# A change to a kernel

A Trainium2 kernel in Tile for eight cores. Each change is traced through the code before it is run; then its result is given, and at the end why.

## The inputs

From the reference program:

~~~python
kernel_name = 'mk_rec_standalone_d1_rec_9885f0'
~~~

The reference program's inputs, by name, type and shape, before any split over the cores:

~~~text
r_inputs: bfloat16 [4096, 201, 64]
L0_rec_att_bn_gamma: bfloat16 [192]
L0_rec_att_bn_beta: bfloat16 [192]
L0_rec_att_bn_mean: bfloat16 [192]
L0_rec_att_bn_var: bfloat16 [192]
L0_rec_att_W1: bfloat16 [192, 128]
L0_rec_att_b1: bfloat16 [128]
L0_rec_att_W2: bfloat16 [128, 64]
L0_rec_att_b2: bfloat16 [64]
L0_rec_att_W3: bfloat16 [64, 1]
L0_rec_att_b3: bfloat16 [1]
L0_rec_din_bn_gamma: bfloat16 [128]
L0_rec_din_bn_beta: bfloat16 [128]
L0_rec_din_bn_mean: bfloat16 [128]
L0_rec_din_bn_var: bfloat16 [128]
L0_rec_din_W1: bfloat16 [128, 200]
L0_rec_din_b1: bfloat16 [200]
L0_rec_din_W2: bfloat16 [200, 80]
L0_rec_din_b2: bfloat16 [80]
L0_rec_f_W: bfloat16 [80, 1]
L0_rec_f_b: bfloat16 [1]
~~~

## The kernel

This version passes the check below. Lines that stand in the diff are not repeated here, as marked.

~~~python
from contextlib import ExitStack
import concourse.tile as tile
from concourse import bass, mybir
from concourse import dve_ops
BF = mybir.dt.bfloat16
F32 = mybir.dt.float32
ALU = mybir.AluOpType
ACTF = mybir.ActivationFunctionType
ENG = mybir.EngineType
NB = 512
BLK = 32
NBLK = NB // BLK
SL = 50
IB = 25
NI = NBLK * IB
CH = 4
NCH = NI // CH
G = 2
# ... lines 19 to 24 stand in the diff
def col(v):
    return v.rearrange("(p o) -> p o", o=1)
def kernel(tc, ins, outs):
    nc = tc.nc
    x = ins["r_inputs"]
    P = {k[len("L0_rec_"):]: v for k, v in ins.items() if k != "r_inputs"}
    out = outs[0]
    with ExitStack() as es:
        es.enter_context(nc.allow_non_contiguous_dma(reason="small parameter vectors"))
        es.enter_context(nc.allow_low_precision(reason="bf16 activations"))
# ... lines 35 to 168 stand in the diff
                                    pattern=[[-4, 16]], channel_multiplier=1)
            nc.gpsimd.affine_select(out=m, in_=m, compare_op=ALU.is_ge, fill=0.0, base=3,
                                    pattern=[[4, 16]], channel_multiplier=-1)
        b2f = cst.tile([128, 1], F32, name="b2f")
# ... lines 173 to 215 stand in the diff
                k = i // IB
# ... lines 217 to 274 stand in the diff
                                in1=a[:].rearrange("p i r -> p (i r)").unsqueeze(2).to_broadcast([128, SL, 16]),
                                op=ALU.mult)
                mas[k] = m
# ... lines 278 to 362 stand in the diff
            inc = co.remote_dma_broadcast_einops(every[:], y[:], remote_sem=recv, repeat="R p f -> S p R f")
            co.wait_inc(recv, inc, acquire=[every[:]])
        nc.sync.dma_start(out=out[:, :].rearrange("(p f) o -> p (f o)", p=1), in_=every[:].rearrange("p r f -> p (r f)"))
~~~

## The check

Each version is built for the chip and then run in the instruction-level simulator with its race detector on. The run must end, and the outputs must be finite and agree with the reference within bounds. A version can fail by a data race, a semaphore race, a deadlock, NaN or inf, wrong values, a read of memory that it has not written, or a refusal by the build. The simulator fills memory that was never written with NaN and refuses most reads of bytes that still belong to an earlier tile. Tile gives a tile its slot at its first write; tiles of one tag take their slots in the order in which the code first writes them, while other ready work may be reordered; a deadlock over slots is found when the kernel is built.

## Change 1, to the kernel above

~~~diff
--- before.py
+++ after.py
@@ -19,6 +19,7 @@
 EPS = 0.001
 SLOPE = 0.0003
 XTB = 7
+SHARE = (1, 0, None)
 BIG = 3.4028234663852886e38
 def input_shard_spec():
     return {"r_inputs": (("core_a", "core_b", "hbm"), None, None)}
@@ -35,134 +36,131 @@
         cst = es.enter_context(tc.sbuf_pool(name="cst", bufs=1))
         xnp = es.enter_context(tc.sbuf_pool(name="xn", bufs=11))
         xtp = es.enter_context(tc.sbuf_pool(name="xt", bufs=XTB))
-        h1p = es.enter_context(tc.sbuf_pool(name="h1", bufs=5))
-        h2p = es.enter_context(tc.sbuf_pool(name="h2", bufs=4))
+        h1p = es.enter_context(tc.sbuf_pool(name="h1", bufs=6))
+        h2p = es.enter_context(tc.sbuf_pool(name="h2", bufs=5))
         aip = es.enter_context(tc.sbuf_pool(name="ai", bufs=2))
         map_ = es.enter_context(tc.sbuf_pool(name="ma", bufs=3))
         psp = es.enter_context(tc.psum_pool(name="psp", bufs=1))
-        p1 = psp.tile([128, 4, 512], F32, name="p1")
+        p1 = [psp.tile([128, 512], F32, name=f"p1{q}") for q in range(4)]
         p2 = psp.tile([128, 2, 512], F32, name="p2")
-        zw = psp.tile([128, 2, 512], F32, name="zw")
+        zw = [psp.tile([128, 512], F32, name=f"zw{r}") for r in range(2)]
+        es.enter_context(tc.manual_schedule(engines={ENG.PE, ENG.Activation, ENG.DVE, ENG.Pool}))
         xn, xt = [None] * NBLK, [None] * NBLK
         def xsrc(k):
             return x[k * BLK:(k + 1) * BLK, 0:200, :].rearrange("b (j s) d -> b j (s d)", j=4)
-        xt[0] = xtp.tile([128, IB, 128], BF, name="xt")
-        xn[0] = xnp.tile([128, SL * 64], BF, name="xn")
-        cuts = [0, 8, 16, 25]
-        for a, b in zip(cuts, cuts[1:]):
-            nc.sync.dma_start(out=xn[0][:, a * 128:b * 128], in_=xsrc(0)[:, :, a * 128:b * 128])
         def load(k):
             xn[k] = xnp.tile([128, SL * 64], BF, name="xn")
             nc.sync.dma_start(out=xn[k][:], in_=xsrc(k))
         def flip(k):
             xt[k] = xtp.tile([128, IB, 128], BF, name="xt")
             nc.sync.dma_start_transpose(out=xt[k][:], in_=xn[k][:])
-        vr = cst.tile([4, 192], BF, name="vr")
+        def row(v):
+            return v.rearrange("(o p) -> o p", o=1)
+        def twice(v):
+            return v.unsqueeze(0).to_broadcast([2] + list(v.shape))
+        cuts = [0, 8, 16, IB]
+        pieces = list(zip(cuts, cuts[1:]))
+        xn0 = [cst.tile([128, b - a, 128], BF, name=f"xn0{a}") for a, b in pieces]
+        xt0 = [cst.tile([128, b - a, 128], BF, name=f"xt0{a}") for a, b in pieces]
+        def load0(q):
+            a, b = pieces[q]
+            nc.sync.dma_start(out=xn0[q][:].rearrange("p i q -> p (i q)"), in_=xsrc(0)[:, :, a * 128:b * 128])
+        vgv = cst.tile([2, 192], BF, name="vgv")
+        vbm = cst.tile([2, 192], BF, name="vbm")
         w1 = cst.tile([128, 3, 128], BF, name="w1")
         news = cst.tile([128, 4, 64], BF, name="news")
-        nc.scalar.dma_start(out=vr[3:4, :], in_=P["att_bn_var"].rearrange("(o p) -> o p", o=1))
-        nc.gpsimd.dma_start(out=vr[0:1, :], in_=P["att_bn_gamma"].rearrange("(o p) -> o p", o=1))
-        nc.scalar.dma_start(out=w1[0:64], in_=P["att_W1"].rearrange("(c p) h -> p c h", p=64))
-        nc.gpsimd.dma_start(out=vr[1:2, :], in_=P["att_bn_beta"].rearrange("(o p) -> o p", o=1))
-        nc.scalar.dma_start(out=w1[64:128], in_=P["att_W1"].rearrange("(c p) h -> p c h", p=64))
-        nc.gpsimd.dma_start(out=vr[2:3, :], in_=P["att_bn_mean"].rearrange("(o p) -> o p", o=1))
+        b1 = cst.tile([65, 128], BF, name="b1")
+        nc.scalar.dma_start(out=vgv[1:2, :], in_=row(P["att_bn_var"]))
+        nc.gpsimd.dma_start(out=vgv[0:1, :], in_=row(P["att_bn_gamma"]))
+        load0(0)
+        for r in range(2):
+            nc.scalar.dma_start(out=w1[r * 64:(r + 1) * 64], in_=P["att_W1"].rearrange("(c p) h -> p c h", p=64))
+        nc.gpsimd.dma_start(out=vbm[0:1, :], in_=row(P["att_bn_beta"]))
+        nc.gpsimd.dma_start(out=vbm[1:2, :], in_=row(P["att_bn_mean"]))
+        load0(1)
         nc.scalar.dma_start(out=news[:], in_=x[:, 200, :].rearrange("(n p) d -> p n d", p=128))
+        load0(2)
         nc.scalar.preload_act_table_set("sigmoid_and_others")
-        load(1)
-        load(2)
-        b1 = cst.tile([128, 1], BF, name="b1")
-        nc.scalar.dma_start(out=b1[:], in_=col(P["att_b1"]))
-        w2 = cst.tile([128, 64], BF, name="w2")
-        nc.scalar.dma_start(out=w2[:], in_=P["att_W2"][:, :])
-        b2 = cst.tile([128, 1], BF, name="b2")
-        w3 = cst.tile([128, 1], BF, name="w3")
-        for r in range(2):
-            nc.scalar.dma_start(out=b2[r * 64:(r + 1) * 64, :], in_=col(P["att_b2"]))
-            nc.scalar.dma_start(out=w3[r * 64:(r + 1) * 64, :], in_=P["att_W3"][:, :])
-        b3 = cst.tile([128, 1], BF, name="b3")
-        nc.scalar.dma_start(out=b3[:], in_=P["att_b3"].rearrange("(o q) -> o q", o=1).to_broadcast([128, 1]))
-        flip(1)
-        for k in range(3, XTB):
+        for k in range(1, XTB):
             load(k)
-            flip(k - 1)
+            if k > 1:
+                flip(k - 1)
         ident = cst.tile([128, 128], BF, name="ident")
         nc.vector.memset(ident[:], 1.0)
         nc.gpsimd.affine_select(out=ident[:], in_=ident[:], compare_op=ALU.is_equal, fill=0.0, base=0,
                                 pattern=[[-1, 128]], channel_multiplier=1)
+        nc.gpsimd.dma_start(out=b1[64:65, :], in_=row(P["att_b1"]))
         half = cst.tile([128, 3], F32, name="half")
         nc.vector.memset(half[:], -0.5)
         mask = cst.tile([128, 16], BF, name="mask")
         nc.vector.memset(mask[:], 1.0)
-        for q, (a, b) in enumerate(zip(cuts, cuts[1:])):
-            for (c0, c1, bank, eng) in ((a, min(b, a + 8), q, q % 2), (a + 8, b, 3, 1)):
-                if c1 <= c0:
-                    continue
-                pt = p1[:, bank, :].bitcast(BF).rearrange("p (i q) -> p i q", q=128)
-                for i in range(c0, c1):
-                    nc.tensor.transpose(pt[:, i - c0, :], xn[0][:, i * 128:(i + 1) * 128], ident[:])
-                if eng:
-                    nc.scalar.copy(out=xt[0][:, c0:c1, :], in_=pt[:, 0:c1 - c0, :])
-                else:
-                    nc.vector.tensor_copy(out=xt[0][:, c0:c1, :], in_=pt[:, 0:c1 - c0, :])
-        pv = zw[:, 0, 0:64].bitcast(BF)
-        for c in range(3):
-            for r in range(2):
-                nc.tensor.transpose(pv[r * 64:(r + 1) * 64, 4 * c:4 * c + 4], vr[:, c * 64:(c + 1) * 64],
-                                    ident[0:4, 0:4])
+        newst = cst.tile([65, NB + BLK], BF, name="newst")
+        nc.vector.memset(newst[0:64, NB:NB + BLK], 0.0)
+        nc.vector.memset(newst[64:65, :], 1.0)
+        def flip0(q):
+            n = pieces[q][1] - pieces[q][0]
+            if q < 2:
+                pt = p1[2 + q][:].bitcast(BF).rearrange("p (i q) -> p i q", q=128)
+            else:
+                pt = p2[:].rearrange("p a f -> p (a f)").bitcast(BF).rearrange("p (i q) -> p i q", q=128)
+            for i in range(n):
+                nc.tensor.transpose(pt[:, i, :], xn0[q][:, i, :], ident[:])
+            (nc.vector.tensor_copy if q == 1 else nc.scalar.copy)(out=xt0[q][:], in_=pt[:, 0:n, :])
+        pv = zw[0][:, 0:64].bitcast(BF)
         av = cst.tile([128, 3, 4], F32, name="av")
-        nc.vector.tensor_copy(out=av[:], in_=pv[:, 0:12].rearrange("p (c q) -> p c q", q=4))
+        def columns(v, o):
+            for c in range(3):
+                for r in range(2):
+                    nc.tensor.transpose(pv[r * 64:(r + 1) * 64, 4 * c + o:4 * c + o + 2], v[:, c * 64:(c + 1) * 64],
+                                        ident[0:2, 0:2])
+            nc.vector.tensor_copy(out=av[:, :, o:o + 2],
+                                  in_=pv[:, 0:12].rearrange("p (c q) -> p c q", q=4)[:, :, o:o + 2])
+        columns(vgv, 0)
         ve = cst.tile([128, 3], F32, name="ve")
-        nc.vector.tensor_scalar(out=ve[:], in0=av[:, :, 3], scalar1=EPS, scalar2=None, op0=ALU.add)
-        sc = cst.tile([128, 3], F32, name="sc")
-        nc.gpsimd.tensor_tensor(out=sc[:], in0=ve[:], in1=half[:], op=ALU.pow)
-        nc.vector.tensor_mul(out=sc[:], in0=sc[:], in1=av[:, :, 0])
+        nc.vector.tensor_scalar(out=ve[:], in0=av[:, :, 1], scalar1=EPS, scalar2=None, op0=ALU.add)
+        rs_ = [cst.tile([128, 2], F32, name="rs0"), cst.tile([128, 1], F32, name="rs1")]
+        nc.gpsimd.tensor_tensor(out=rs_[0][:], in0=ve[:, 0:2], in1=half[:, 0:2], op=ALU.pow)
+        nc.gpsimd.tensor_tensor(out=rs_[1][:], in0=ve[:, 2:3], in1=half[:, 2:3], op=ALU.pow)
+        flip0(0)
+        wg = cst.tile([128, 3, 128], F32, name="wg")
+        for c in (1, 0):
+            nc.vector.tensor_scalar(out=wg[:, c, :], in0=w1[:, c, :], scalar1=av[:, c, 0:1], scalar2=None, op0=ALU.mult)
+        columns(vbm, 2)
         tb = cst.tile([128, 128], F32, name="tb")
-        nc.vector.tensor_scalar(out=tb[:], in0=w1[:, 1, :], scalar1=sc[:, 1:2], scalar2=None, op0=ALU.mult)
+        nc.vector.tensor_scalar(out=tb[:], in0=wg[:, 1, :], scalar1=rs_[0][:, 1:2], scalar2=None, op0=ALU.mult)
         aw = cst.tile([128, 128], BF, name="aw")
-        nc.vector.scalar_tensor_tensor(out=aw[:], in0=w1[:, 0, :], scalar=sc[:, 0:1], in1=tb[:], op0=ALU.mult, op1=ALU.subtract)
-        bw = cst.tile([64, 128], BF, name="bw")
-        nc.vector.scalar_tensor_tensor(out=bw[:], in0=w1[0:64, 2, :], scalar=sc[0:64, 2:3], in1=tb[0:64, :], op0=ALU.mult, op1=ALU.add)
-        sh = cst.tile([128, 3], F32, name="sh")
-        nc.vector.tensor_mul(out=sh[:], in0=sc[:], in1=av[:, :, 2])
-        nc.vector.tensor_sub(out=sh[:], in0=av[:, :, 1], in1=sh[:])
-        w1f = cst.tile([64, 3, 128], F32, name="w1f")
-        nc.gpsimd.tensor_copy(out=w1f[:], in_=w1[0:64])
-        newst = cst.tile([64, NB], BF, name="newst")
-        pn = p2[0:64, 0, 0:256].bitcast(BF)
-        for n in range(4):
-            nc.tensor.transpose(pn[:, n * 128:(n + 1) * 128], news[:, n, :], ident[:])
-        nc.vector.tensor_copy(out=newst[:], in_=pn)
-        pc0 = zw[:, 1, 0:1]
-        for c in range(3):
-            nc.tensor.matmul(pc0, w1f[:, c, :], sh[0:64, c:c + 1], start=c == 0, stop=c == 2)
-        const = cst.tile([128, 1], F32, name="const")
-        nc.vector.tensor_add(out=const[:], in0=pc0, in1=b1[:])
-        pc = p2[:, 1, :]
-        nc.tensor.matmul(pc, bw[:], newst[:], start=True, stop=True)
-        ccx = cst.tile([128, NBLK, BLK, 4], F32, name="ccx")
-        pcv = pc.rearrange("h (k b) -> h k b", b=BLK)
-        nc.vector.tensor_scalar(out=ccx[:, 0], in0=pcv[:, 0, :].unsqueeze(2).to_broadcast([128, BLK, 4]),
-                                scalar1=const[:, 0:1], scalar2=None, op0=ALU.add)
-        nc.scalar.activation(out=ccx[:, 1:].rearrange("h k b j -> h (k b) j"),
-                             in_=pc[:, BLK:].unsqueeze(2).to_broadcast([128, NB - BLK, 4]),
-                             func=ACTF.Identity, bias=const[:, 0:1])
-        chl = cst.tile([128, NBLK, 4, BLK], BF, name="chl")
-        ce = cst.tile([128, NBLK, 128], BF, name="ce")
-        for q, (a, b) in enumerate(((0, 1), (1, 8), (8, 16))):
-            v = nc.vector if q == 0 else nc.gpsimd
-            for r in range(2):
-                v.tensor_copy(out=chl[:, a:b, 2 * r, :], in_=ccx[:, a:b, :, 0])
-                v.tensor_sub(out=chl[:, a:b, 2 * r + 1, :], in0=ccx[:, a:b, :, 0], in1=chl[:, a:b, 2 * r, :])
-            pe_ = zw[:, q % 2, :].bitcast(BF).rearrange("p (k h) -> p k h", h=128)
-            for k in range(a, b):
-                nc.tensor.transpose(pe_[:, k - a, :], chl[:, k].rearrange("h a b -> h (a b)"), ident[:])
-            (nc.vector.tensor_copy if q == 0 else nc.scalar.copy)(out=ce[:, a:b, :], in_=pe_[:, 0:b - a, :])
-        i32 = cst.tile([128, 32], F32, name="i32")
-        nc.vector.tensor_reduce(out=i32[:], in_=ident[:].rearrange("p (q b) -> p b q", q=4), op=ALU.add,
-                                axis=mybir.AxisListType.X)
+        nc.vector.scalar_tensor_tensor(out=aw[:], in0=wg[:, 0, :], scalar=rs_[0][:, 0:1], in1=tb[:],
+                                       op0=ALU.mult, op1=ALU.subtract)
+        sc = cst.tile([64, 3], F32, name="sc")
+        nc.vector.tensor_mul(out=sc[:, 0:2], in0=rs_[0][0:64, :], in1=av[0:64, 0:2, 0])
+        nc.vector.tensor_mul(out=sc[:, 2:3], in0=rs_[1][0:64, :], in1=av[0:64, 2:3, 0])
+        bw = cst.tile([65, 128], BF, name="bw")
+        nc.vector.scalar_tensor_tensor(out=bw[0:64, :], in0=w1[0:64, 2, :], scalar=sc[:, 2:3], in1=tb[0:64, :],
+                                       op0=ALU.mult, op1=ALU.add)
+        sh = cst.tile([64, 3], F32, name="sh")
+        shb = cst.tile([64, 3], BF, name="shb")
+        nc.vector.tensor_mul(out=sh[:], in0=sc[:], in1=av[0:64, :, 3])
+        nc.vector.tensor_sub(out=shb[:], in0=av[0:64, :, 2], in1=sh[:])
+        i32 = cst.tile([128, 32], BF, name="i32")
+        nc.gpsimd.tensor_add(out=i32[:], in0=ident[:, 0:32], in1=ident[:, 64:96])
         ind = cst.tile([128, CH, 32, 4], BF, name="ind")
         for i in range(CH):
             nc.gpsimd.tensor_copy(out=ind[:, i, :, :], in_=i32[:].unsqueeze(2).to_broadcast([128, 32, 4]))
+        pn = zw[1][0:64, 0:256].bitcast(BF)
+        for n in range(4):
+            nc.tensor.transpose(pn[:, n * 128:(n + 1) * 128], news[:, n, :], ident[:])
+        nc.scalar.copy(out=newst[0:64, 0:NB], in_=pn)
+        flip0(1)
+        w2 = cst.tile([128, 64], BF, name="w2")
+        b2 = cst.tile([128, 1], BF, name="b2")
+        w3 = cst.tile([128, 1], BF, name="w3")
+        b3 = cst.tile([128, 1], BF, name="b3")
+        nc.gpsimd.dma_start(out=w2[:], in_=P["att_W2"][:, :])
+        for r in range(2):
+            nc.gpsimd.dma_start(out=b2[r * 64:(r + 1) * 64, :], in_=col(P["att_b2"]))
+        for r in range(2):
+            nc.gpsimd.dma_start(out=w3[r * 64:(r + 1) * 64, :], in_=P["att_W3"][:, :])
+        nc.gpsimd.dma_start(out=b3[:], in_=P["att_b3"].rearrange("(o q) -> o q", o=1).to_broadcast([128, 1]))
         for r in range(2):
             m = mask[r * 64:(r + 1) * 64, :]
             nc.gpsimd.affine_select(out=m, in_=m, compare_op=ALU.is_ge, fill=0.0, base=0,
@@ -173,43 +171,80 @@
         nc.gpsimd.tensor_copy(out=b2f[:], in_=b2[:])
         b3f = cst.tile([128, 1], F32, name="b3f")
         nc.gpsimd.tensor_copy(out=b3f[:], in_=b3[:])
+        CCG = ((0, 1), (1, 4), (4, 16))
+        ccx = [cst.tile([128, b - a, BLK * 4], F32, name=f"ccx{a}") for a, b in CCG]
+        ce = [cst.tile([128, 4, 128], BF, name=f"ce{q}") for q in range(4)]
+        pc = zw[0]
+        def cc_of(k):
+            q = [q for q, (a, b) in enumerate(CCG) if a <= k < b][0]
+            return ccx[q][:, k - CCG[q][0], :]
+        def batch_part():
+            for c in range(3):
+                nc.tensor.matmul(zw[1][64:65, 256:384], shb[:, c:c + 1], w1[0:64, c, :], start=c == 0, stop=c == 2)
+            nc.vector.tensor_add(out=bw[64:65, :], in0=zw[1][64:65, 256:384], in1=b1[64:65, :])
+            nc.tensor.matmul(pc[:], bw[:], newst[:, 0:NB], start=True, stop=True)
+            spread(0, nc.vector.tensor_copy)
+        def spread(q, copy):
+            a, b = CCG[q]
+            copy(out=ccx[q][:].rearrange("h k (b j) -> h (k b) j", j=4),
+                 in_=pc[:, a * BLK:b * BLK].unsqueeze(2).to_broadcast([128, (b - a) * BLK, 4]))
+        def by_rows(q, bank, copy):
+            for k in range(4 * q, 4 * q + 4):
+                for r in range(2):
+                    nc.tensor.matmul(bank[r * 64:(r + 1) * 64, (k - 4 * q) * 128:(k - 4 * q + 1) * 128],
+                                     newst[:, k * BLK:k * BLK + 64], bw[:], start=True, stop=True)
+            copy(out=ce[q][:].rearrange("p k h -> p (k h)"), in_=bank)
         dv = cst.tile([64, 4, 2], BF, name="dv")
-        for q, n in enumerate(("gamma", "beta", "mean", "var")):
-            nc.gpsimd.dma_start(out=dv[:, q, :], in_=P["din_bn_" + n].rearrange("(c p) -> p c", p=64))
         d1 = cst.tile([64, 2, 200], BF, name="d1")
-        nc.gpsimd.dma_start(out=d1[:], in_=P["din_W1"].rearrange("(c p) h -> p c h", p=64))
         db1 = cst.tile([1, 200], BF, name="db1")
-        nc.gpsimd.dma_start(out=db1[:], in_=P["din_b1"].rearrange("(o p) -> o p", o=1))
         d2 = cst.tile([100, 2, 80], BF, name="d2")
-        nc.gpsimd.dma_start(out=d2[:], in_=P["din_W2"].rearrange("(c p) h -> p c h", p=100))
         db2 = cst.tile([1, 80], BF, name="db2")
-        nc.gpsimd.dma_start(out=db2[:], in_=P["din_b2"].rearrange("(o p) -> o p", o=1))
         fw = cst.tile([80, 1], BF, name="fw")
-        nc.gpsimd.dma_start(out=fw[:], in_=P["f_W"][:, :])
         fb = cst.tile([1, 1], BF, name="fb")
-        nc.gpsimd.dma_start(out=fb[:], in_=col(P["f_b"]))
         dvv = cst.tile([64, 2], F32, name="dvv")
-        nc.gpsimd.tensor_scalar(out=dvv[:], in0=dv[:, 3, :], scalar1=EPS, scalar2=1.0, op0=ALU.add, op1=ALU.mult)
         dsc = cst.tile([64, 2], F32, name="dsc")
-        nc.gpsimd.tensor_tensor(out=dsc[:], in0=dvv[:], in1=half[0:64, 0:2], op=ALU.pow)
-        nc.gpsimd.tensor_mul(out=dsc[:], in0=dsc[:], in1=dv[:, 0, :])
         dsh = cst.tile([64, 2], F32, name="dsh")
-        nc.gpsimd.tensor_mul(out=dsh[:], in0=dsc[:], in1=dv[:, 2, :])
-        nc.gpsimd.tensor_sub(out=dsh[:], in0=dv[:, 1, :], in1=dsh[:])
         d1f = cst.tile([64, 2, 200], F32, name="d1f")
-        nc.gpsimd.tensor_copy(out=d1f[:], in_=d1[:])
         du = cst.tile([128, 200], BF, name="du")
         dn = cst.tile([64, 200], BF, name="dn")
-        nc.gpsimd.tensor_scalar(out=du[0:64, :], in0=d1[:, 0, :], scalar1=dsc[:, 0:1], scalar2=1.0, op0=ALU.mult, op1=ALU.mult)
-        nc.gpsimd.tensor_scalar(out=dn[:], in0=d1[:, 1, :], scalar1=dsc[:, 1:2], scalar2=1.0, op0=ALU.mult, op1=ALU.mult)
-        nc.gpsimd.dma_start(out=du[64:128, :], in_=du[0:64, :])
         ones = cst.tile([1, NB], BF, name="ones")
-        nc.gpsimd.memset(ones[:], 1.0)
         fbf = cst.tile([1, 1], F32, name="fbf")
-        nc.gpsimd.tensor_copy(out=fbf[:], in_=fb[:])
         bd1 = cst.tile([1, 200], BF, name="bd1")
+        def din_load():
+            for q, n in enumerate(("gamma", "beta", "mean", "var")):
+                nc.gpsimd.dma_start(out=dv[:, q, :], in_=P["din_bn_" + n].rearrange("(c p) -> p c", p=64))
+            nc.gpsimd.dma_start(out=d1[:], in_=P["din_W1"].rearrange("(c p) h -> p c h", p=64))
+            nc.gpsimd.dma_start(out=db1[:], in_=row(P["din_b1"]))
+            nc.gpsimd.dma_start(out=d2[:], in_=P["din_W2"].rearrange("(c p) h -> p c h", p=100))
+            nc.gpsimd.dma_start(out=db2[:], in_=row(P["din_b2"]))
+            nc.gpsimd.dma_start(out=fw[:], in_=P["f_W"][:, :])
+            nc.gpsimd.dma_start(out=fb[:], in_=col(P["f_b"]))
+        def din_fold():
+            nc.gpsimd.tensor_scalar(out=dvv[:], in0=dv[:, 3, :], scalar1=EPS, scalar2=1.0, op0=ALU.add, op1=ALU.mult)
+            nc.gpsimd.tensor_tensor(out=dsc[:], in0=dvv[:], in1=half[0:64, 0:2], op=ALU.pow)
+            nc.gpsimd.tensor_mul(out=dsc[:], in0=dsc[:], in1=dv[:, 0, :])
+            nc.gpsimd.tensor_mul(out=dsh[:], in0=dsc[:], in1=dv[:, 2, :])
+            nc.gpsimd.tensor_sub(out=dsh[:], in0=dv[:, 1, :], in1=dsh[:])
+            nc.gpsimd.tensor_copy(out=d1f[:], in_=d1[:])
+            nc.gpsimd.tensor_scalar(out=du[0:64, :], in0=d1[:, 0, :], scalar1=dsc[:, 0:1], scalar2=1.0,
+                                    op0=ALU.mult, op1=ALU.mult)
+            nc.gpsimd.tensor_scalar(out=dn[:], in0=d1[:, 1, :], scalar1=dsc[:, 1:2], scalar2=1.0,
+                                    op0=ALU.mult, op1=ALU.mult)
+            nc.gpsimd.dma_start(out=du[64:128, :], in_=du[0:64, :])
+            nc.gpsimd.memset(ones[:], 1.0)
+            nc.gpsimd.tensor_copy(out=fbf[:], in_=fb[:])
         ust = cst.tile([128, NB], BF, name="ust")
         h1s, h2s, mas = {}, {}, {}
+        def xt_ap(k, rs, i, n):
+            if k:
+                return xt[k][rs, i:i + n, :]
+            q = [q for q, (a, b) in enumerate(pieces) if a <= i < b][0]
+            return xt0[q][rs, i - cuts[q]:i - cuts[q] + n, :]
+        def xn_ap(k, rs, i):
+            if k:
+                return xn[k][rs, i * 128:(i + 1) * 128]
+            q = [q for q, (a, b) in enumerate(pieces) if a <= i < b][0]
+            return xn0[q][rs, i - cuts[q], :]
         def segs(c):
             i = c * CH
             while i < (c + 1) * CH:
@@ -217,58 +252,60 @@
                 e = min((c + 1) * CH, (k + 1) * IB)
                 yield k, i - k * IB, e - i, i - c * CH
                 i = e
+        def l1_c(c, k, n, o):
+            r = SHARE[c % 3]
+            if r is not None:
+                rs = slice(r * 64, (r + 1) * 64)
+                nc.tensor.matmul(p1[(c % 2) * 2 + r][:, o * 128:(o + n) * 128], ce[k // 4][rs, k % 4, :],
+                                 ind[rs, 0:n, :, :], start=False, stop=True)
         def l1(c):
             ss = list(segs(c))
-            act = {0: 1, 1: 0, 2: None}[c % 3]
-            pb = [p1[:, (c % 2) * 2 + r, :] for r in range(2)]
             for k, i0, n, o in ss:
                 for r in range(2):
                     rs = slice(r * 64, (r + 1) * 64)
-                    nc.tensor.matmul(pb[r][:, o * 128:(o + n) * 128], aw[rs, :], xt[k][rs, i0:i0 + n, :],
-                                     start=True, stop=act != r)
-                if act is not None:
-                    rs = slice(act * 64, (act + 1) * 64)
-                    nc.tensor.matmul(pb[act][:, o * 128:(o + n) * 128], ce[rs, k, :], ind[rs, 0:n, :, :],
-                                     start=False, stop=True)
-            h = h1p.tile([128, 2, CH * 128], BF, name="h1")
-            h1s[c] = h
-            def addrelu(o_ap, i_ap, k, n):
-                nc.vector.custom_op(
-                    dve_ops.TENSOR_ADD_SAT,
-                    out=o_ap.rearrange("p (i q) -> p i q", q=128), in0=i_ap.rearrange("p (i q) -> p i q", q=128),
-                    in1=ccx[:, k].rearrange("h b j -> h (b j)").unsqueeze(1).to_broadcast([128, n, 128]),
-                    s0=BIG, s1=0.0)
-            if act is None and len(ss) == 1:
-                b0 = (c % 2) * 2
-                addrelu(h[:].rearrange("p r f -> p (r f)"), p1[:, b0:b0 + 2, :].rearrange("p r f -> p (r f)"),
-                        ss[0][0], 2 * CH)
-                return
+                    nc.tensor.matmul(p1[(c % 2) * 2 + r][:, o * 128:(o + n) * 128], aw[rs, :], xt_ap(k, rs, i0, n),
+                                     start=True, stop=SHARE[c % 3] != r)
+                if len(ss) > 1:
+                    l1_c(c, k, n, o)
+        def l1_out(c):
+            act = SHARE[c % 3]
+            pb = [p1[(c % 2) * 2 + r] for r in range(2)]
+            hr = [h1p.tile([128, CH * 128], BF, name=f"h1{r}") for r in range(2)]
+            h1s[c] = hr
+            ss = list(segs(c))
+            if len(ss) == 1:
+                l1_c(c, ss[0][0], CH, 0)
             for r in range(2):
                 if act == r:
-                    nc.scalar.activation(out=h[:, r, :], in_=pb[r], func=ACTF.Relu)
-                else:
-                    for k, i0, n, o in ss:
-                        sl = slice(o * 128, (o + n) * 128)
-                        addrelu(h[:, r, sl], pb[r][:, sl], k, n)
+                    nc.scalar.activation(out=hr[r][:], in_=pb[r][:], func=ACTF.Relu)
+                    continue
+                for k, i0, n, o in ss:
+                    sl = slice(o * 128, (o + n) * 128)
+                    nc.vector.custom_op(
+                        dve_ops.TENSOR_ADD_SAT,
+                        out=hr[r][:, sl].rearrange("p (i q) -> p i q", q=128),
+                        in0=pb[r][:, sl].rearrange("p (i q) -> p i q", q=128),
+                        in1=cc_of(k).unsqueeze(1).to_broadcast([128, n, 128]), s0=BIG, s1=0.0)
         def l2(cs):
             for q, c in enumerate(cs):
                 for r in range(2):
-                    nc.tensor.matmul(p2[r * 64:(r + 1) * 64, q, :], w2[:], h1s[c][:, r, :], start=True, stop=True)
+                    nc.tensor.matmul(p2[r * 64:(r + 1) * 64, q, :], w2[:], h1s[c][r][:], start=True, stop=True)
             h = h2p.tile([128, G, CH * 128], BF, name="h2")
             nc.scalar.activation(out=h[:, 0:len(cs), :], in_=p2[:, 0:len(cs), :], func=ACTF.Relu, bias=b2f[:, 0:1])
             for q, c in enumerate(cs):
                 h2s[c] = h[:, q, :]
+        ais = {}
         def l3(gi):
             k, i = divmod(gi, IB)
             c, o = divmod(gi, CH)
             for r in range(2):
                 rs = slice(r * 64, (r + 1) * 64)
-                nc.tensor.matmul(zw[:, r, i:i + 1], h2s[c][rs, o * 128:(o + 1) * 128], w3[rs, :],
+                nc.tensor.matmul(zw[r][:, i:i + 1], h2s[c][rs, o * 128:(o + 1) * 128], w3[rs, :],
                                  start=i == 0, stop=True, skip_group_check=True)
             if i == IB - 1:
                 a = aip.tile([128, IB, 2], F32, name="ai")
-                nc.scalar.activation(out=a[:].rearrange("p i r -> p r i"), in_=zw[:, :, 0:IB], func=ACTF.Sigmoid,
-                                     bias=b3f[:, 0:1])
+                for r in range(2):
+                    nc.scalar.activation(out=a[:, :, r], in_=zw[r][:, 0:IB], func=ACTF.Sigmoid, bias=b3f[:, 0:1])
                 m = map_.tile([128, SL, 16], BF, name="ma")
                 v = nc.vector if k == NBLK - 1 else nc.gpsimd
                 v.tensor_tensor(out=m[:], in0=mask[:].unsqueeze(1).to_broadcast([128, SL, 16]),
@@ -278,85 +315,117 @@
         def wsum(k, i):
             for r in range(2):
                 rs = slice(r * 64, (r + 1) * 64)
-                nc.tensor.matmul(zw[:, r, 64:96], xn[k][rs, i * 128:(i + 1) * 128],
-                                 mas[k][rs, 2 * i:2 * i + 2, :],
+                nc.tensor.matmul(zw[r][:, 64:96], xn_ap(k, rs, i), mas[k][rs, 2 * i:2 * i + 2, :],
                                  start=i == 0 and k == NBLK - 1, stop=i == IB - 1, skip_group_check=True)
             if i == IB - 1:
-                for r in range(2):
-                    rs = slice(r * 64, (r + 1) * 64)
-                    nc.vector.tensor_copy(
-                        out=ust[rs, k * BLK:(k + 1) * BLK].rearrange("d (r b) -> d r b", r=2),
-                        in_=zw[rs, :, 64 + 16 * r:80 + 16 * r])
+                for par in range(2):
+                    rs = slice(par * 64, (par + 1) * 64)
+                    for r in range(2):
+                        o = k * BLK + 16 * r
+                        nc.vector.tensor_copy(out=ust[rs, o:o + 16], in_=zw[r][rs, 64 + 16 * par:80 + 16 * par])
         a1 = cst.tile([100, 2, NB], BF, name="a1")
         t1 = cst.tile([100, 2, NB], F32, name="t1")
         a2 = cst.tile([80, NB], BF, name="a2")
         y = cst.tile([1, NB], BF, name="y")
         def din_bias():
             for c in range(2):
-                nc.tensor.matmul(p1[0:1, 3, 0:200], dsh[:, c:c + 1], d1f[:, c, :], start=c == 0, stop=c == 1)
-            nc.vector.tensor_add(out=bd1[:], in0=p1[0:1, 3, 0:200], in1=db1[:])
+                nc.tensor.matmul(p1[3][0:1, 0:200], dsh[:, c:c + 1], d1f[:, c, :], start=c == 0, stop=c == 1)
+            nc.vector.tensor_add(out=bd1[:], in0=p1[3][0:1, 0:200], in1=db1[:])
         def din(lo, hi):
             s, n = slice(lo, hi), hi - lo
             for m in range(2):
                 ms = slice(m * 100, (m + 1) * 100)
-                pd = p1[0:100, m, 0:n]
+                pd = p1[m][0:100, 0:n]
                 nc.tensor.matmul(pd, bd1[:, ms], ones[:, s], start=True, stop=False)
-                nc.tensor.matmul(pd, dn[:, ms], newst[:, s], start=False, stop=False)
+                nc.tensor.matmul(pd, dn[:, ms], newst[0:64, s], start=False, stop=False)
                 nc.tensor.matmul(pd, du[:, ms], ust[:, s], start=False, stop=True)
-            pd = p1[0:100, 0:2, 0:n]
-            nc.vector.tensor_scalar(out=t1[:, :, s], in0=pd, scalar1=SLOPE, scalar2=None, op0=ALU.mult)
-            nc.vector.tensor_tensor(out=a1[:, :, s], in0=pd, in1=t1[:, :, s], op=ALU.max)
-            pd = p1[0:80, 2, 0:n]
+            for m in range(2):
+                pd = p1[m][0:100, 0:n]
+                nc.vector.tensor_scalar(out=t1[:, m, s], in0=pd, scalar1=SLOPE, scalar2=None, op0=ALU.mult)
+                nc.vector.tensor_tensor(out=a1[:, m, s], in0=pd, in1=t1[:, m, s], op=ALU.max)
+            pd = p1[2][0:80, 0:n]
             nc.tensor.matmul(pd, db2[:], ones[:, s], start=True, stop=False)
             for m in range(2):
                 nc.tensor.matmul(pd, d2[:, m, :], a1[:, m, s], start=False, stop=m == 1)
             nc.vector.tensor_scalar(out=t1[0:80, 0, s], in0=pd, scalar1=SLOPE, scalar2=None, op0=ALU.mult)
             nc.vector.tensor_tensor(out=a2[:, s], in0=pd, in1=t1[0:80, 0, s], op=ALU.max)
-            nc.tensor.matmul(p1[0:1, 3, 0:n], fw[:], a2[:, s], start=True, stop=True)
-            nc.scalar.activation(out=y[:, s], in_=p1[0:1, 3, 0:n], func=ACTF.Sigmoid, bias=fbf[:, 0:1])
+            nc.tensor.matmul(p1[3][0:1, 0:n], fw[:], a2[:, s], start=True, stop=True)
+            nc.scalar.activation(out=y[:, s], in_=p1[3][0:1, 0:n], func=ACTF.Sigmoid, bias=fbf[:, 0:1])
         zp = wp = 0
         ready = {}
         rnd = 0
-        biased = False
         flipped = XTB - 1
-        with tc.manual_schedule(engines={ENG.PE, ENG.Activation, ENG.DVE}):
-            while wp < NI:
-                g = rnd * G
-                while flipped < min(NBLK, (g * CH) // IB + XTB):
-                    if flipped + 1 < NBLK:
-                        load(flipped + 1)
-                    flip(flipped)
-                    flipped += 1
-                for c in range(g, min(g + G, NCH)):
-                    l1(c)
-                cs = [c for c in range(g - G, g) if 0 <= c < NCH]
+        def gates(lim):
+            nonlocal zp
+            for _ in range(10):
+                if zp == NI or zp // CH >= lim or (zp % IB == 0 and wp < (zp // IB - 1) * IB):
+                    return
+                l3(zp)
+                zp += 1
+                if zp % IB == 0:
+                    ready[zp // IB - 1] = rnd
+                    return
+        def sums(late):
+            nonlocal wp
+            for _ in range(25 if late else 13):
+                if wp == NI or not ready.get(wp // IB, rnd) + (0 if late else 1) < rnd:
+                    return
+                wsum(*divmod(wp, IB))
+                wp += 1
+                if wp % IB == 0:
+                    if wp == NI - IB:
+                        din(0, NB - BLK)
+                    return
+        while wp < NI:
+            g = rnd * G
+            late = g >= NCH
+            while flipped < min(NBLK, (g * CH) // IB + XTB):
+                if flipped + 1 < NBLK:
+                    load(flipped + 1)
+                flip(flipped)
+                flipped += 1
+            if rnd == 0:
+                l1(0)
+                batch_part()
+                by_rows(0, zw[1][:], nc.scalar.copy)
+                flip0(2)
+                l1_out(0)
+                l1(1)
+                l1_out(1)
+                spread(1, nc.scalar.copy)
+                by_rows(1, p2[:, 0, :], nc.scalar.copy)
+                by_rows(2, p2[:, 1, :], nc.scalar.copy)
+                rnd += 1
+                continue
+            if rnd == 2:
+                spread(2, nc.scalar.copy)
+                by_rows(3, zw[1][:], nc.scalar.copy)
+            if rnd == 6:
+                din_load()
+            if rnd == 12:
+                din_fold()
+            if g < NCH:
+                l1(g)
+                l1_out(g)
+            cs = [c for c in range(g - G, g) if 0 <= c < NCH]
+            if late:
                 if cs:
                     l2(cs)
-                if g >= NCH and not biased:
+                if cs and cs[-1] == NCH - 1:
                     din_bias()
-                    biased = True
-                n = 0
-                while wp < NI and ready.get(wp // IB, rnd) + 1 < rnd and n < 12:
-                    wsum(*divmod(wp, IB))
-                    wp += 1
-                    n += 1
-                    if wp % IB == 0:
-                        if wp == NI - IB:
-                            assert biased
-                            din(0, NB - BLK)
-                        break
-                n = 0
-                while zp < NI and zp // CH < g - G and n < 12:
-                    if zp % IB == 0 and wp < (zp // IB - 1) * IB:
-                        break
-                    l3(zp)
-                    zp += 1
-                    n += 1
-                    if zp % IB == 0:
-                        ready[zp // IB - 1] = rnd
-                        break
-                rnd += 1
-            din(NB - BLK, NB)
+            lim = g - G if late else g - 2 * G
+            if zp // IB < min(zp + 9, lim * CH) // IB:
+                sums(late)
+                gates(lim)
+            else:
+                gates(lim)
+                sums(late)
+            if not late:
+                l1(g + 1)
+                l1_out(g + 1)
+                l2(cs)
+            rnd += 1
+        din(NB - BLK, NB)
         every = cst.tile([1, 8, NB], BF, name="every")
         with tc.collective(replica_groups=[list(range(8))], shared_outs=[every[:]], sems=1) as co:
             (recv,) = co.sems
~~~

### Trace

1. The hunks in order.
 - `SHARE = (1, 0, None)` names the old `act` choice.
 - h1 goes to two tags of 6 slots, h2 to 5 slots.
 - PSUM: `p1` becomes four one-bank tiles, `zw` two, `p2` keeps two.
 - `manual_schedule` now covers everything from the start and adds Pool.
 - Block 0 gets its own cst tiles `xn0`, `xt0`.
 - Parameter rows split into `vgv`, `vbm`. `newst` becomes [65, 544] with a row of ones, and `bw` gets row 64 for the constant.
 - `chl` goes. `ce` comes from direct matmuls (`by_rows`), `ccx` is split in three, and `ind` is built from a new `i32`.
 - The din setup moves to rounds 6 and 12. `l1` splits into `l1`/`l1_out`. `gates`, `sums` and the main loop are rewritten.

2. Space. PSUM is 4+2+2 = 8 banks, exactly full. SBUF pools: xn 11×6400 = 70400, xt 44800, h1 12288, h2 10240, ma 4800, ai 400. The printed cst tiles come to about 55000 (xn0+xt0 12800, ccx 8192, every 8192, ce 4096, t1 4096, the rest small). The sum is near 198000 of about 212992, so it fits with margin.

3. Parameter folding. `columns(vgv, 0)` puts gamma in `av[..,0]` and var in `av[..,1]`; `columns(vbm, 2)` puts beta in 2 and mean in 3. Output offset 4c+o is even, so each two-element bf16 transpose fills one aligned word, as the Trainium skill's PSUM page requires. The DVE copy takes only `o:o+2`, so no unwritten column is read. `ve` uses index 1, `wg` and `sc` index 0, `shb = av2 - sc*av3`. `aw = wg0*rs0 - wg1*rs1` equals the old formula, and `bw[0:64]` likewise. All are written before use.

4. Row 64. `zw[1][64:65, 256:384]` gets three matmuls with K=64, M=1, output start partition 64, a legal column tile. `bw[64:65]` adds `b1[64:65]`, which the Pool DMA wrote; one PSUM and one SBUF input. `newst[64:65, :]` is memset to 1, columns 512:544 of rows 0:64 to 0, and rows 0:64 of 0:512 come from `pn`. Is any of the 65×544 unwritten? No, those three writes cover it.

5. `by_rows`. The k-th `lhsT` is `newst[:, 32k:32k+64]`; k=0 gives 0:64, k=7 gives 224:288, k=15 gives 480:544, the last column. Output rows 0..31 of each half hold batches of block k, rows 32..63 those of k+1. Would the second half leak into l1? `i32 = ident[:,0:32] + ident[:,64:96]` is nonzero only at rows 0..31 and 64..95, so `ind` multiplies the extra rows by zero, and they are finite. No leak. The low part of the old split is lost, leaving one bf16 rounding of the sum on about a third of the outputs; that is the size of the other bf16 roundings.

6. Block 0. Pieces are 0:8, 8:16, 16:25. `flip0(0)`, `flip0(1)` use one bank each (8×128 bf16 = 2 KiB). `flip0(2)` needs 9×128, spanning both p2 banks, with index 8 starting exactly at the second; no transpose crosses. Chunks start at 0, 4, .., 24, so `xt_ap` never straddles a cut, and chunk 6 splits into i=24 of block 0 and 0:3 of block 1. In range.

7. l1 accumulation. For one segment, l1 issues `start=True`, and `l1_c` adds later in `l1_out`. In round 0, `batch_part`, `by_rows(0)` and `flip0(2)` come between; they touch zw and p2, not p1[0:2], so p1[1]'s bits survive. With two segments, `l1_c` runs inside the loop before the next `start=True` clears the bank, so the first segment is finished. Row half r always goes to bank r, so two row tiles never share a bank. `l1_out(0)` reads `ce[0]` and `ccx[0]`, written just before.

8. Early reuse of zw and p2. `pc = zw[0]` is read by `spread(2)` in round 2; `by_rows(3)` uses zw[1] then. `l3` starts only when `lim = 2r-4 > 0`, round 3. `by_rows(1)`, `(2)` use p2 in round 0; `l2` first writes it in round 1. These accesses are dependencies between tile accesses in program order, which Tile turns into semaphores. Nothing is lost.

9. The loop by hand, in groups. Round 3: zp=8; 4: 16; 5: 24; 6: 25, ready[0]=6. Round 7: zp=35; 8: 45, wp=13; 9: sums first, wp=25, zp=50; 10: 60; 11: 70, wp=38; 12: wp=50, zp=75. A block takes three rounds. Block 7 ends in round 27 (limit 200). Block 8: 208, 216, 224, then 225 in round 31; afterwards every third round, so block 14 ends in round 49 (limit 376). Round 50 (late): zp=385, then 25 sums, wp=375, `din(0, 480)`. Round 51: 395; 52: 400, ready[15]=52; 53: wp=400, exit.

10. Does wsum find cleared bits? For k<15 it uses `start=False`, and relies on the clear by `l3` of block k+1 at i=0 over the whole bank. That l3 must lie after wsum k-1 and before wsum k. The first is `wp < (zp // IB - 1) * IB`. For the second: round 7 l3(25), round 8 wsum(0); round 28 l3(200), round 29 wsum(7). Round 50 is tight: min(384, 392)//25 = 15 = zp//25, so `gates` runs first, then the sums of block 14. Block 15 uses `start=True` itself. Holds throughout.

11. Slots under fixed engine order. h2: l2 in round r makes pair r-1 and needs pair r-6 freed, zp ≥ 8r-40 on PE; step 9 shows zp within about 7 of 8r-16. h1: chunks g-2..g+1 live, 4 of 6. ma and ai: one or two live. xt: flip(8) in round 7 needs xt[1], last read by chunk 12 in round 6. xn: load(12) in round 16 needs wsum(1), done by round 12. No engine waits on its own later instruction.

12. Late part. `din_bias` follows l2 of chunks 98, 99 in round 50 and precedes `din(0, 480)`. din data is loaded in round 6, folded in round 12. `newst[0:64, s]` excludes the ones row. `ust` copies map parity to partition half and bank to batch half, as the old rearrange did. `nonlocal` covers both counters; the names used are defined before their call.

13. The collective now sits inside the manual schedule with Pool pinned. Its remote DMA reads `y`, written by both din calls earlier, and program order remains valid. How the builder treats this pairing is not shown by any printed line.

14. Weighing. No certain fault was met. The riskiest access is wsum's `start=False` accumulation in a bank shared with l3; the `wp < (zp // IB - 1) * IB` test and the ready-round delay close it. Remaining doubt lies in bf16 `ce` accuracy and the widened manual schedule. The forecast is that the version passes.

Verdict before the run: it passes the check (chance of passing: 79 in 100).

### Result

The version passed the check.

## Why change 1 passed

A near version deadlocked:

~~~text
concourse.bass_interp.DeadlockException: Deadlock detected!
Tile h2_1468 (needed by I-1469, InstActivation from kernel.py::287) is waiting for a slot of tag 'h2' (without tag= or offset=, a tile's tag is its name) of pool 'h2' (bufs=4); all of that tag's slots are held by h2_1259, h2_1307, h2_1351, h2_1414.
Tile xt_1718 (needed by I-1719, InstDmaTransposeAnt from kernel.py::56) is waiting for a slot of tag 'xt' (without tag= or offset=, a tile's tag is its name) of pool 'xt' (bufs=7); all of that tag's slots are held by xt_1045, xt_1200, xt_1355, xt_1506, xt_562, xt_723, xt_890.
[cut]
~~~

From that version to this one (the hunks that bear on the fault; 2 others are left out):

~~~diff
--- before.py
+++ after.py
@@ -38,5 +38,5 @@
         xtp = es.enter_context(tc.sbuf_pool(name="xt", bufs=XTB))
         h1p = es.enter_context(tc.sbuf_pool(name="h1", bufs=6))
-        h2p = es.enter_context(tc.sbuf_pool(name="h2", bufs=4))
+        h2p = es.enter_context(tc.sbuf_pool(name="h2", bufs=5))
         aip = es.enter_context(tc.sbuf_pool(name="ai", bufs=2))
         map_ = es.enter_context(tc.sbuf_pool(name="ma", bufs=3))
@@ -361,5 +368,5 @@
         def sums(late):
             nonlocal wp
-            for _ in range(25 if late else 10):
+            for _ in range(25 if late else 13):
                 if wp == NI or not ready.get(wp // IB, rnd) + (0 if late else 1) < rnd:
                     return
~~~

The place closest to breaking is the h2 ring. `l2` of round r stores pair r-1. Its Activation write needs an old pair whose last readers are `l3` matmuls on PE, and the next round's `l2` cannot rewrite `p2` until that write is done. PE therefore stops at the `l2` matmuls of round r+1 and issues no `l3` later than those of that round's gates.

The near version had `25 if late else 10` and `bufs=4`. Ten sums a round spread a block over three rounds, so `wp < (zp // IB - 1) * IB` made the gates lose a whole round for every two blocks. By recount from the code, zp is 50, 100, 150 after rounds 10, 17, 24: 50 columns in seven rounds, against 56 produced. `l2` of round 23 needs columns 144 to 151 read, but zp is 150 after rounds 23 and 24, and `l3(150)` comes in round 25. The message shows this: `h2_1468` waits while four tiles hold all slots. The xt wait is likely downstream.

With 13, a block's sums take two rounds (13 and 12) and the gates do not stall. The fifth slot adds margin; alone it would run out in round 37 by the same count (not run). The deciding rule, a slot freed only by the last access to its tile (here a read by `l3`) under fixed engine order, comes from the code and the message.

On a chip. No chip run of this version is shown, and a pass in the simulator leaves that open.

The trace in hindsight. The forecast was right. Steps 9 and 11 decided it: the round-by-round zp and wp values, set against the h2 requirement of 8r-40, recount correctly, and they rest on the 13 in `sums` and the five slots. Step 13 left the collective inside the manual schedule to unseen builder behaviour, and step 14 left the accuracy of the bf16 `ce` open; the result settles both for this check only. The trace named no second fault. Step 11 did not say how little slack ten sums a round would leave.

To carry over. When per-round quotas drive a ring of slots under a fixed engine order, count rounds per block for the producer and for each gated consumer, including rounds lost to a gate, and check the lag against the slots over the whole loop. A ring that suffices in the first rounds can still run out later if the lag grows.
